# A change to a kernel

A Trainium2 kernel in raw Bass. Each change is traced through the code before it is run; then its result is given, and at the end why.

## The inputs

From the reference program:

~~~python
kernel_name = 'mk_metaformer_d1_conv_nchw256_r4_01f3b1'
~~~

The reference program's inputs, by name, type and shape:

~~~text
x: float32 [8, 64, 32, 32]
L0_conv_Wqkv: float32 [192, 64]
L0_conv_bqkv: float32 [192]
L0_conv_Wout: float32 [64, 64]
L0_conv_bout: float32 [64]
L0_ffn_Wr: float32 [64, 8]
L0_ffn_br: float32 [8]
L0_ffn_W1: float32 [8, 64, 128]
L0_ffn_b1: float32 [8, 128]
L0_ffn_W2: float32 [8, 128, 64]
L0_ffn_b2: float32 [8, 64]
L0_ffn_gamma: float32 [64]
L0_ffn_beta: float32 [64]
~~~

## The kernel

This version passes the check below. Parts that the changes do not touch are left out, as marked.

~~~python
from contextlib import ExitStack
import concourse.bass as bass
from concourse import mybir
from concourse.alu_op_type import AluOpType as ALU
F32 = mybir.dt.float32
F16 = mybir.dt.float16
BF16 = mybir.dt.bfloat16
U32 = mybir.dt.uint32
ACT = mybir.ActivationFunctionType
AX_X = mybir.AxisListType.X
P = 128
B, C, N = 8, 64, 1024
NP = B // 2
CH = N // P
G2 = 2 * CH
HALF = N // 2
HEADS = 8
# ... lines 18 to 24 stand in the diff
_COLS = [("wT", 3 * C + E), ("wvT", C), ("woT", C), ("bk", C), ("b2T", E), ("b1T", E), ("br", E),
         ("bq", 1), ("bv", 1), ("bout", 1), ("gamma", 1), ("beta", 1)]
_CONS = [("ident", P), ("cen2", P), ("cend", P), ("mean2", 32), ("mask", C)]
# ... lines 28 to 34 left out
OFF_W, W_COLS = offsets(_COLS)
OFF_C, C_COLS = offsets(_CONS)
OFF_B, B_COLS = offsets(_CONB)
def build_program(nc, x_tok, x_cha, small, w12, consts, constb, out):
    with ExitStack() as ctx:
        def sb(name, shape, dt=F32):
            return ctx.enter_context(nc.sbuf_tensor(name, shape, dt))
        def sem(name):
            return ctx.enter_context(nc.semaphore(name))
        wsm = sb("wsm", [P, W_COLS])
        cst = sb("cst", [P, C_COLS])
        cstb = sb("cstb", [P, B_COLS], BF16)
        w12_sb = sb("w12_sb", [P, E * F])
        XT = sb("XT", [P, NP, N])
        X = sb("X", [P, NP, N])
        T = sb("T", [P, NP, N])
        UT = sb("UT", [P, NP, CH, P + 2])
        U = sb("U", [P, NP, N])
# ... lines 53 to 57 left out
        H = sb("H", [P, 2, 2, N])
        ZS, V, OUT = U, XT, XT
        wTc = sb("wTc", [P, 3 * C + E])
        wvc = sb("wvc", [P, C])
        bqs = sb("bqs", [P, 1])
        w1hl = sb("w1hl", [P, E, 2, F], F16)
        w2c = sb("w2c", [P, E * C])
        b2c = sb("b2c", [P, E])
        bst = sb("bst", [P, 2, 2 * G2, 6])
        cmp1 = sb("cmp1", [P, 2, 4, 2 * G2])
        rt1 = sb("rt1", [P, 2, 2 * G2])
        Gs = sb("Gs", [P, 2, 2 * (P + 2)])
        p1s = sb("p1s", [P, 2, 2, C])
# ... lines 71 to 77 left out
        MTs = sb("MTs", [P, NP, C])
        bvbd = sb("bvbd", [P, 2])
# ... lines 80 to 87 stand in the diff
        rd = sb("rd", [P, 2, G2])
        R3 = sb("R3", [P, 2, 3, G2], BF16)
        RR = sb("RR", [3 * G2, 2, P], BF16)
        su = sb("su", [P, B])
        sw = sb("sw", [P, B * E])
        ones_m = sb("ones_m", [P, P])
        rout = sb("rout", [P, 4, B * E])
        rx = sb("rx", [P, 2, (E + 1) * B])
        rsm = sb("rsm", [P, 8, B])
        m8 = sb("m8", [P, B, 8])
# ... lines 98 to 105 stand in the diff
            a, b = OFF_W[name]
            return wsm[p0:p1, a:b]
        def cf(name, p0=0, p1=P):
            a, b = OFF_C[name]
            return cst[p0:p1, a:b]
        def cb(name, p0=0, p1=P):
            a, b = OFF_B[name]
            return cstb[p0:p1, a:b]
# ... lines 114 to 117 left out
        WQ, WK, WR = slice(0, C), slice(C, 2 * C), slice(3 * C, 3 * C + E)
        pA = ctx.enter_context(nc.psum_tensor("pA", [P, N], F32))
        pB = ctx.enter_context(nc.psum_tensor("pB", [P, N], F32))
        pC = ctx.enter_context(nc.psum_tensor("pC", [P, N], F32))
        pS = ctx.enter_context(nc.psum_tensor("pS", [P, HALF], F32))
        pM = ctx.enter_context(nc.psum_tensor("pM", [P, HALF], F32))
        ut, cv = pA, pC
        rb = [pC, pA]
        h_ps, y_ps = [pA, pB], pC
# ... lines 127 to 129 left out
            return ap.rearrange("p (l c) -> p l c", l=2)
        ps_g = [q[:, 0:2 * G1] for q in small_bank]
# ... lines 132 to 137 stand in the diff
        ps_rt2 = pB[0:3 * G2, 0:P].bitcast(BF16)
        ps_rt3 = [q[0:3 * G2, 0:P // 2].bitcast(BF16) for q in (pS, pS, pS, pB)]
        rb3 = [[pS[:, :], pS[:, :]]] * (NP - 1) + [[pB[:, HALF:N], pA[:, HALF:N]]]
# ... lines 141 to 157 stand in the diff
            to = slice(b, b + n)
            link(engine.tensor_copy(R3[:, to, 0, :], src))
            engine.tensor_tensor(rd[:, to, :], src, R3[:, to, 0, :], ALU.subtract)
            link(engine.tensor_tensor(R3[:, to, 1, :], src, R3[:, to, 0, :], ALU.subtract))
            engine.tensor_tensor(R3[:, to, 2, :], rd[:, to, :], R3[:, to, 1, :], ALU.subtract).then_inc(done, 1)
        def add_residual(engine, queue, p, h):
            queue.wait_ge(s["vv"], 2 * p + h + 1)
# ... lines 165 to 191 stand in the diff
                    for h in range(2):
                        sp.dma_start(ST[half * C:(half + 1) * C, 2 * p:2 * p + 2, h * HALF:(h + 1) * HALF],
                                     src[h * C:(h + 1) * C, p, :].rearrange("c (b n) -> c b n", b=2)
                                     ).then_inc(s_st[p], 16)
# ... lines 196 to 212 stand in the diff
            def evac_u(p):
                act.wait_ge(s["tb"], p + 1)
                nc.scalar.copy(U[:, p, :], ut[:, :]).then_inc(s["u"], 1)
# ... lines 216 to 221 left out
            def evac_b1(g):
                act.wait_ge(s["b1"], g + 1)
                nc.scalar.copy(B1s[:, g, :, :], ps_b1[g]).then_inc(s["b1s"], 1)
            def evac_mt(g):
                act.wait_ge(s["mt"], g + 1)
                nc.scalar.copy(MTs[:, 2 * g:2 * g + 2, :], ps_mt[g]).then_inc(s["mts"], 1)
            def square_t(p):
                act.wait_ge(s["t"], 2 * p + 2)
                if p >= 2:
                    act.wait_ge(s["row"], p - 1)
                nc.scalar.activation(SQ[:, p % 2, :], T[:, p, :], ACT.Square).then_inc(s_sq[p], 1)
            def evac_rows(p):
# ... lines 234 to 236 left out
                nc.scalar.copy(RW[:, p % 2, :], moment_bank[p % 2][:, :]).then_inc(s["rw"], 1)
            def round_hi(p):
                act.wait_ge(s["uf"], 2 * p + 2)
# ... lines 240 to 300 stand in the diff
                    if n:
                        act.wait_ge(s["zs"], 2 * p + 1)
                    cols = slice(b * HALF, (b + 1) * HALF)
                    nc.scalar.activation(SQ[:, p % 2, cols], y_ps[:, cols], ACT.Square,
                                         bias=c2[:, 2 * p + b:2 * p + b + 1]).then_inc(s["sq3"], 1)
            def evac_rows3(p):
                act.wait_ge(s["row3"], p + 1)
                if p >= 2:
                    act.wait_ge(s["mom3"], p - 1)
                nc.scalar.copy(RW[:, p % 2, 0:HALF // 2], pM[:, 0:HALF // 2]).then_inc(s["rw3"], 1)
            for step in range(TOP * NP):
# ... lines 312 to 326 stand in the diff
            def link(ins):
# ... lines 328 to 337 stand in the diff
                nc.gpsimd.tensor_tensor(LO[:, p, :], UF[:, p, :], HI[:, p, :],
# ... lines 339 to 391 stand in the diff
                if p >= 2:
                    pool.wait_ge(s["rt3"], p - 1)
                else:
                    pool.wait_ge(s["rt"], 2)
                split3(nc.gpsimd, link, p % 2, 1, r3[:, p:p + 1, :], s["s3"])
                if p >= 1:
                    add_residual(nc.gpsimd, pool, p - 1, 0)
# ... lines 399 to 405 stand in the diff
            def link(ins, between=None):
                count[0] += 1
                ins.then_inc(s["dve"], 1)
# ... lines 409 to 432 stand in the diff
            def more_stats():
                for _ in range(1):
                    if done_stats[0] < B * CH:
                        last_stats[0] = token_stats(done_stats[0])
# ... lines 437 to 451 stand in the diff
                link(nc.vector.scalar_tensor_tensor(out=vbs[:, g, 0, :, :], in0=bk, scalar=float(N), in1=ps_vb[g],
                                                    op0=ALU.mult, op1=ALU.add))
# ... lines 454 to 462 left out
            def att_scores(g):
                dve.wait_ge(s["s_ps"], g + 1)
                link(nc.vector.tensor_tensor(sm[:, g, :, :], vbs[:, g, 1, :, :], ps_s[g], ALU.add))
                nc.vector.tensor_reduce(nmx[:, g, :], sm[:, g, :, :], AX_X, ALU.max, negate=True).then_inc(s["sms"], 1)
            def att_probs(g):
                dve.wait_ge(s["exs"], g + 1)
                link(nc.vector.reciprocal(ssum[:, g, 1, :], ssum[:, g, 0, :]))
                nc.vector.tensor_tensor(A[:, g, :, :], Ex[:, g, :, :],
                                        ssum[:, g, 1, :].unsqueeze(2).broadcast_to([P, 2, C]),
                                        ALU.mult).then_inc(s["a_sb"], 1)
            def att_bias(g):
                dve.wait_ge(s["mts"], g + 1)
                nc.vector.tensor_tensor(cbs[:, 4 * g:4 * g + 4], w("bout").broadcast_to([P, 4]), ps_cb[g],
                                        ALU.add).then_inc(s["cbs"], 1)
            def residual1(p, batches=(0, 1)):
                dve.wait_ge(s["cbs"], p // 2 + 1)
                dve.wait_ge(s_x[p], 32)
                for b in batches:
                    cols, i = slice(b * HALF, (b + 1) * HALF), 2 * p + b
                    dve.wait_ge(s["conv"], i + 1)
                    nc.vector.scalar_tensor_tensor(out=T[:, p, cols], in0=cv[:, cols], scalar=cbs[:, i:i + 1],
                                                   in1=X[:, p, cols], op0=ALU.add, op1=ALU.add).then_inc(s["t"], 1)
            def read_moments(p):
                dve.wait_ge(s["mom"], p + 1)
                g, cols = p // 2, slice(p % 2 * G2, (p % 2 + 1) * G2)
                pm = moments_of(moment_bank[p % 2])
                nc.vector.tensor_scalar(by_half(cmp2[:, g, 0, cols]), pm[:, 0], RSQRT ** 0.5 / S_U, None, ALU.mult)
                nc.vector.tensor_scalar(by_half(cmp2[:, g, 1, cols]), pm[:, 1], RSQRT / S_U ** 2,
                                        RSQRT * EPS_T / S_U ** 2, ALU.mult, ALU.add).then_inc(s["red2"], 1)
            def rstd2(g, between=None):
                dve.wait_ge(s["red2"], 2 * (g + 1))
                link(nc.vector.tensor_tensor(cmp2[:, g, 2, :], cmp2[:, g, 0, :], cmp2[:, g, 0, :], ALU.mult))
# ... lines 495 to 502 stand in the diff
                    dve.wait_ge(s["rb"], 2 * g)
                nc.vector.tensor_copy(RR[:, :, :].rearrange("p l n -> p (l n)"), ps_rt2).then_inc(s["rr"], 1)
            def normal2(p):
                dve.wait_ge(s["rb"], p + 1)
                for b in range(2):
                    cols, i = slice(b * HALF, (b + 1) * HALF), 2 * p + b
# ... lines 509 to 511 left out
            for i in range(2 * G2):
                last = token_stats(i)
# ... lines 514 to 544 stand in the diff
                calls[0] += 1
# ... lines 546 to 551 left out
            def rows_between():
                calls[0] += 1
# ... lines 554 to 559 stand in the diff
            normal2(2)
            normal2(3)
            def be(ap):
                return ap.rearrange("p (b e) -> p b e", e=E)
            def over_e(ap):
                return ap.unsqueeze(2).broadcast_to([P, B, E])
# ... lines 566 to 598 left out
            nc.vector.tensor_tensor(be(rx[:, 0, 0:B * E]), be(rout[:, 3, :]),
                                    m8[:, :, 0:1].broadcast_to([P, B, E]), ALU.subtract).then_inc(s["rx2"], 1)
            for i in range(2, B):
# ... lines 602 to 621 stand in the diff
                    if b:
                        dve.wait_ge(s["sq3"], 2 * p + 1)
                    cols, i = slice(b * HALF, (b + 1) * HALF), 2 * p + b
                    nc.vector.tensor_scalar(ZS[:, p, cols], y_ps[:, cols], c2[:, i:i + 1], w("gamma"),
                                            ALU.add, ALU.mult).then_inc(s["zs"], 1)
            def rstd3(p):
                dve.wait_ge(s["mom3"], p + 1)
                pm = moments_of(pM)
                nc.vector.tensor_scalar(by_half(v3[:, p, :]), pm[:, 0], RSQRT, RSQRT * EPS_T, ALU.mult,
                                        ALU.add).then_inc(s["red3"], 1)
                dve.wait_ge(s["red3"], p + 1)
                if p == 0:
# ... lines 634 to 640 stand in the diff
                    dve.wait_ge(s["rb3"], 2 * (p - 1))
                nc.vector.tensor_copy(RR[:, p % 2, :], ps_rt3[p]).then_inc(s["rr3"], 1)
            def scale_z(p, h):
# ... lines 644 to 651 stand in the diff
                if p >= 1:
# ... lines 653 to 658 left out
                if p == NP - 1:
                    dve.wait_ge(s["pow3"], NP)
# ... lines 661 to 671 stand in the diff
            mm = nc.tensor.matmul
            def half(ap, b):
                return ap[b * C:(b + 1) * C]
            def gram(p):
                g, l = p // 2, p % 2
# ... lines 677 to 688 stand in the diff
                    last = nc.tensor.transpose(ut[:, j * P:(j + 1) * P], UT[:, p, j, 1:P + 1], cf("ident"))
                last.then_inc(s["tb"], 1)
            def att_p1(g):
                pe.wait_ge(s["gs"], g + 1)
                for l in range(2):
                    for b in range(2):
                        c0 = l * G1 + 1 + b * C
                        mm(half(ps_p1[g][:, l, :], b), half(Gs[:, g, c0:c0 + C], b), half(wTc[:, WK], b),
                           start=True, stop=True)
                        last = mm(half(ps_vb[g][:, l, :], b), half(Gs[:, g, l * G1:l * G1 + 1], b).broadcast_to([C, C]),
                                  half(wTc[:, WK], b), start=True, stop=True)
                last.then_inc(s["p1"], 1)
# ... lines 701 to 707 left out
            def att_b1(g):
                pe.wait_ge(s["a_sb"], g + 1)
                for l in range(2):
                    for b in range(2):
                        last = mm(half(ps_b1[g][:, l, :], b), half(A[:, g, l, :], b), half(w("woT"), b),
                                  start=True, stop=True)
                last.then_inc(s["b1"], 1)
# ... lines 715 to 745 left out
                    last = nc.tensor.transpose(bank[:, k * P:(k + 1) * P], rw[:, k * P:(k + 1) * P], cf("ident"))
# ... lines 747 to 757 left out
            def turn(dst, l):
                return nc.tensor.transpose(dst, R3[:, l, :, :].rearrange("p k g -> p (k g)"), cb("identb"))
# ... lines 760 to 765 stand in the diff
                    last = turn(ps_rt2[:, l * P:(l + 1) * P], l)
                last.then_inc(s["rt"], 1)
# ... lines 768 to 787 left out
            def centre_w2(experts):
                for e in experts:
                    last = mm(ps_w2[:, e * C:(e + 1) * C], w12_sb[C:P, e * F:(e + 1) * F], cf("cend", C, P)[:, 0:C],
# ... lines 791 to 850 stand in the diff
            columns2(3)
# ... lines 852 to 860 left out
            keep_awake(5)
# ... lines 862 to 894 stand in the diff
                    pe.wait_ge(s["sq3"], 2 * p)
# ... lines 896 to 925 left out
            def turn3(p):
                pe.wait_ge(s["s3"], p + 1)
                if 1 <= p < NP - 1:
# ... lines 929 to 935 stand in the diff
                    up(step)
                if step > TOP * NP and odd and q + 1 < NP:
# ... lines 938 to 942 left out
                def between():
# ... lines 944 to 957 left out
def kernel(x, L0_conv_Wqkv, L0_conv_bqkv, L0_conv_Wout, L0_conv_bout, L0_ffn_Wr, L0_ffn_br, L0_ffn_W1, L0_ffn_b1,
# ... lines 959 to 978 left out
    small = np.ascontiguousarray(np.concatenate([parts[n] for n, _ in _COLS], axis=1))
# ... lines 980 to 982 left out
    x_tok = np.ascontiguousarray(np.asarray(x).reshape(NP, 2, C, CH, P).transpose(4, 0, 3, 1, 2).reshape(P, NP, N))
    x_cha = np.ascontiguousarray(np.asarray(x).reshape(NP, P, N).transpose(1, 0, 2))
# ... lines 985 to 995 left out
    sel = np.zeros((P, CH, P), np.float32)
# ... lines 997 to 1006 left out
    args = [nc.dram_tensor(n, a.shape, mybir.dt.from_np(a.dtype), kind="ExternalInput").ap()
            for n, a in arrays.items()]
    args.append(nc.dram_tensor("out_dram", (P, NP, N), F32, kind="ExternalOutput").ap())
# ... lines 1010 to 1013 left out
~~~

## The check

Each version is built for the chip and then run in the instruction-level simulator with its race detector on. The run must end, and the outputs must be finite and agree with the reference within bounds. A version can fail by a data race, a semaphore race, a deadlock, NaN or inf, wrong values, a read of memory that it has not written, or a refusal by the build. The simulator fills memory that was never written with NaN and refuses most reads of bytes that still belong to an earlier tile.

## Change 1, to the kernel above

~~~diff
--- before.py
+++ after.py
@@ -18,7 +18,8 @@
 D = C // HEADS
 E, F = 8, 128
 TOP = 2
-RSQRT = (8 / 3) ** 2
+RSQRT = 13.314428630185905
+RS_A0, RS_A1, RS_A2, RS_A3 = -3.0727744284785232, 1.6324990948619877, 2.8033168883754556, 4.4108093219280375
 CAPACITY = float(-(-(B * N * 5 // 4) // E))
 EPS_C, EPS_T = 1e-6, 1e-5
 S_U, S_W = 16.0, 64.0
@@ -80,8 +81,7 @@
         cbs = sb("cbs", [P, B])
         RW = sb("RW", [P, 2, HALF])
         cmp2 = sb("cmp2", [P, 2, 4, 2 * G2])
-        seed = sb("seed", [P, 2 * G2], U32)
-        nwt = sb("nwt", [P, 2, 2 * G2])
+        nwt = sb("nwt", [P, 3, 2 * G2])
         r2 = sb("r2", [P, NP, G2])
         v3 = sb("v3", [P, NP, G2])
         r3 = sb("r3", [P, NP, G2])
@@ -98,8 +98,12 @@
         i8 = sb("i8", [P, B, 8], U32)
         wk = sb("wk", [P, B, TOP])
         w2g = sb("w2g", [P, 2, 2, TOP, C])
-        b1g = sb("b1g", [P, 2, 2, TOP])
-        b2g = sb("b2g", [P, 2, 2, TOP])
+        iota = sb("iota", [P, E])
+        i8f = sb("i8f", [P, TOP, B])
+        hot = sb("hot", [P, TOP, B * E])
+        hb = sb("hb", [P, 3, B * E])
+        b1s = sb("b1s", [P, TOP, B])
+        wz = sb("wz", [P, HALF], BF16)
         c2 = sb("c2", [P, B])
         gtab = sb("gtab", [P, 1])
         def w(name, p0=0, p1=P):
@@ -132,6 +136,7 @@
         ps_p1 = [pair_view(q[:, 260:388]) for q in small_bank]
         ps_vb = [pair_view(q[:, 0:128]) for q in small_bank]
         ps_s = [pair_view(q[:, 128:256]) for q in small_bank]
+        ps_aw = pB[:, 0:HALF]
         ps_b1, ps_mt, ps_cb = ps_p1, ps_vb, [q[:, 388:392] for q in small_bank]
         moment_bank = [pM, pS]
         ps_w2 = pB[:, HALF:N]
@@ -141,17 +146,17 @@
         ps_lg, ps_wr = pS[:, 0:B * E], pS[:, B * E:B * E + E]
         s_cst, s_cstb, s_wsm, s_w12 = sem("s_cst"), sem("s_cstb"), sem("s_wsm"), sem("s_w12")
         s_xt = [sem(f"s_xt{p}") for p in range(NP)]
-        s_xt_first = sem("s_xt_first")
+        s_xh = [[sem(f"s_xh{p}{h}") for h in range(2)] for p in range(2)]
         s_x = [sem(f"s_x{p}") for p in range(NP)]
         s_ut = [sem(f"s_ut{p}") for p in range(NP)]
         s_fin = [sem(f"s_fin{i}") for i in range(2 * NP)]
         s_sq = [sem(f"s_squared{p}") for p in range(NP)]
         s_st = [sem(f"s_st{p}") for p in range(NP)]
         s_out = [sem(f"s_out{p}") for p in range(NP)]
-        names = ("ones onesm wrp sw bvz bvd wcp wcv gram gs tb u p1 p1s s_ps sms exs a_sb b1 b1s mt mts cbs conv t "
+        names = ("ones wz iota onesm wrp sw bvz bvd wcp wcv gram gs tb u p1 p1s s_ps sms exs a_sb b1 b1s mt mts cbs conv t "
                  "row rw mom pow1 pow2 red2 r3 rt rr rb uf hi lo w1p w1h w1l w2p w2v lg rexp1 rexp2 "
                  "half_tanh rx1 rx2 rx3 wkd top "
-                 "g1 g2 c2d mm1 gelu mm2 zs sq3 row3 rw3 mom3 red3 pow3 s3 rt3 rr3 rb3 vv tbeta dve pool").split()
+                 "g2 b1d c2d mm1 gelu mm2 zs sq3 row3 rw3 mom3 red3 pow3 s3 rt3 rr3 rb3 vv tbeta dve pool").split()
         s = {n: sem("s_" + n) for n in names}
         block = ctx.enter_context(nc.Block())
         def split3(engine, link, b, n, src, done):
@@ -165,27 +170,17 @@
             queue.wait_ge(s["tbeta"], p + 1)
             cols = slice(h * HALF, (h + 1) * HALF)
             engine.tensor_tensor(OUT[:, p, cols], V[:, p, cols], T[:, p, cols], ALU.add).then_inc(s_fin[2 * p + h], 1)
-        def scale_tokens(engine, queue, p):
-            g, l = p // 2, p % 2
-            queue.wait_ge(s["pow1"], g + 1)
-            queue.wait_ge(s["ones"], 1)
-            engine.tensor_tensor(
-                UT[:, p, :, 1:P + 1].rearrange("p j (b c) -> p j b c", b=2),
-                XT[:, p, :].rearrange("p (j b c) -> p j b c", b=2, c=C),
-                rt1[:, g, l * G2:(l + 1) * G2].rearrange("p (j b) -> p j b", b=2).unsqueeze(3)
-                .broadcast_to([P, CH, 2, C]), ALU.mult).then_inc(s_ut[p], 1)
         @block.sync
         def _(sp):
-            sp.dma_start(XT[:, 0, 0:HALF], x_tok[:, 0, 0:HALF]).then_inc(s_xt_first, 16)
-            sp.dma_start(XT[:, 1, :], x_tok[:, 1, :]).then_inc(s_xt[1], 16)
+            for p in range(2):
+                sp.dma_start(XT[:, p, 0:HALF], x_tok[:, p, 0:HALF]).then_inc(s_xh[p][0], 16)
+            sp.dma_start(wsm[:, :], small).then_inc(s_wsm, 16)
             for p in range(2, NP):
                 sp.dma_start(XT[:, p, :], x_tok[:, p, :]).then_inc(s_xt[p], 16)
-            sp.dma_start(wsm[:, :], small).then_inc(s_wsm, 16)
             for p in range(NP):
                 for b in range(2):
-                    sp.dma_start(X[:, p, b * HALF:(b + 1) * HALF],
-                                 x_cha[b * C:(b + 1) * C, p, :].rearrange("c (h n) -> h c n", h=2)
-                                 ).then_inc(s_x[p], 16)
+                    sp.dma_start(X[0:C, p, b * HALF:(b + 1) * HALF],
+                                 x_cha[b * C:(b + 1) * C, p, 0:HALF]).then_inc(s_x[p], 16)
             for p in range(NP):
                 for half, src, done in ((0, HI, s["hi"]), (1, LO, s["lo"])):
                     sp.wait_ge(done, p + 1)
@@ -196,17 +191,22 @@
             for p in range(NP):
                 for b in range(2):
                     sp.wait_ge(s_fin[2 * p + b], 1)
-                    sp.dma_start(out[b * C:(b + 1) * C, p, :].rearrange("c (h n) -> h c n", h=2),
-                                 OUT[:, p, b * HALF:(b + 1) * HALF]
-                                 ).then_inc(s_out[p], 16)
+                    for h in range(2 if p < NP - 1 else 1):
+                        sp.dma_start(out[b * C:(b + 1) * C, p, h * HALF:(h + 1) * HALF],
+                                     OUT[h * C:(h + 1) * C, p, b * HALF:(b + 1) * HALF]).then_inc(s_out[p], 16)
             for p in range(NP):
-                sp.wait_ge(s_out[p], 32)
+                sp.wait_ge(s_out[p], 64)
         @block.scalar
         def _(act):
-            act.dma_start(XT[:, 0, HALF:N], x_tok[:, 0, HALF:N]).then_inc(s_xt[0], 16)
+            for p in range(2):
+                act.dma_start(XT[:, p, HALF:N], x_tok[:, p, HALF:N]).then_inc(s_xh[p][1], 16)
             act.dma_start(cst[:, :], consts).then_inc(s_cst, 16)
             act.dma_start(w12_sb[:, :], w12).then_inc(s_w12, 16)
             act.dma_start(cstb[:, :], constb).then_inc(s_cstb, 16)
+            for p in range(NP):
+                for b in range(2):
+                    act.dma_start(X[C:P, p, b * HALF:(b + 1) * HALF],
+                                  x_cha[b * C:(b + 1) * C, p, HALF:N]).then_inc(s_x[p], 16)
             def evac_gram(g):
                 act.wait_ge(s["gram"], g + 1)
                 nc.scalar.copy(Gs[:, g, :], ps_g[g]).then_inc(s["gs"], 1)
@@ -240,61 +240,68 @@
                 nc.scalar.copy(HI[:, p, :], UF[:, p, :]).then_inc(s["hi"], 1)
             def add_beta(p):
                 nc.scalar.activation(T[:, p, :], T[:, p, :], ACT.Identity, bias=w("beta")).then_inc(s["tbeta"], 1)
-            act.wait_ge(s["w1p"], 1)
-            nc.scalar.mul(w1hl[:, :, 0, :], pC[:, :].rearrange("p (e f) -> p e f", e=E), S_W).then_inc(s["w1h"], 1)
             act.wait_ge(s["wcp"], 1)
-            nc.scalar.mul(wTc[:, WQ], pS[:, 0:C], D ** -0.5)
-            nc.scalar.copy(wTc[:, C:3 * C + E], pS[:, C:3 * C + E])
+            nc.scalar.mul(wTc[:, WQ], ps_aw[:, 0:C], D ** -0.5)
+            nc.scalar.copy(wTc[:, C:3 * C + E], ps_aw[:, C:3 * C + E])
             nc.scalar.mul(bqs[:, :], w("bq"), D ** -0.5)
-            nc.scalar.copy(b2c[:, :], pS[:, 260:260 + E])
-            nc.scalar.copy(wvc[:, :], pS[:, 300:300 + C]).then_inc(s["wcv"], 1)
+            nc.scalar.copy(b2c[:, :], ps_aw[:, 260:260 + E])
+            nc.scalar.copy(wvc[:, :], ps_aw[:, 300:300 + C]).then_inc(s["wcv"], 1)
             act.wait_ge(s["bvz"], 1)
             act.wait_ge(s_wsm, 16)
             for b in range(2):
                 nc.scalar.copy(bvbd[b * C:(b + 1) * C, b:b + 1], w("bv", b * C, (b + 1) * C)).then_inc(s["bvd"], 1)
+            act.wait_ge(s["w1p"], 1)
+            nc.scalar.mul(w1hl[:, :, 0, :], pC[:, :].rearrange("p (e f) -> p e f", e=E), S_W).then_inc(s["w1h"], 1)
             evac_gram(0)
             evac_u(0)
             evac_u(1)
             softmax_exp(0)
+            evac_gram(1)
             evac_b1(0)
+            evac_u(2)
             evac_mt(0)
-            evac_u(2)
-            evac_gram(1)
-            square_t(0)
             evac_u(3)
             softmax_exp(1)
+            square_t(0)
+            evac_b1(1)
+            evac_mt(1)
             evac_rows(0)
-            evac_b1(1)
+            act.wait_ge(s["w2p"], 2)
+            nc.scalar.copy(w2c[:, :], ps_w2).then_inc(s["w2v"], 1)
             evac_rows(1)
-            evac_mt(1)
             square_t(2)
             square_t(3)
             evac_rows(2)
             evac_rows(3)
-            act.wait_ge(s["w2p"], 2)
-            nc.scalar.copy(w2c[:, :], ps_w2).then_inc(s["w2v"], 1)
             for p in range(NP):
                 round_hi(p)
-            for n, src, dst in ((1, rout[:, 1, :], rout[:, 2, :]), (2, rx[:, 0, :], rx[:, 1, :])):
-                act.wait_ge(s[f"rx{n}"], 1)
-                nc.scalar.activation(dst, src, ACT.Exp).then_inc(s[f"rexp{n}"], 1)
-                if n == 1:
-                    add_beta(0)
-                    add_beta(1)
+            act.wait_ge(s["rx1"], 1)
+            nc.scalar.activation(rout[:, 2, :], rout[:, 1, :], ACT.Exp).then_inc(s["rexp1"], 1)
             nc.scalar.activation(gtab[:, :], w("bout"), ACT.Gelu)
-            act.wait_ge(s["rx3"], 1)
-            nc.scalar.activation(rsm[:, 7, :], rsm[:, 6, :], ACT.Tanh, scale=0.5).then_inc(s["half_tanh"], 1)
+            act.wait_ge(s["rx2"], 1)
+            nc.scalar.activation(rx[:, 1, :], rx[:, 0, :], ACT.Tanh, scale=0.5).then_inc(s["rexp2"], 1)
+            def half_tanh():
+                act.wait_ge(s["rx3"], 1)
+                nc.scalar.activation(rsm[:, 7, :], rsm[:, 6, :], ACT.Tanh, scale=0.5).then_inc(s["half_tanh"], 1)
+            def first_expert(k, b):
+                act.wait_ge(s["top"], 1)
+                return nc.scalar.value_load(i8[0:1, b, k:k + 1], min_val=0, max_val=E - 1)
+            def gelu_bias(p, k, b):
+                if p == 0:
+                    return w("b1T")[:, bass.ds(first_expert(k, b), 1)]
+                act.wait_ge(s["b1d"], k + 1)
+                return b1s[:, k, 2 * p + b:2 * p + b + 1]
             def gelu(p, k, b):
                 step = TOP * p + k
+                bias = gelu_bias(p, k, b)
                 act.wait_ge(s["mm1"], 2 * step + b + 1)
                 if step >= 2:
                     act.wait_ge(s["mm2"], step - 1)
-                nc.scalar.activation(H[:, step % 2, b, :], h_ps[b][:, :], ACT.Gelu,
-                                     bias=b1g[:, p % 2, b, k:k + 1],
+                nc.scalar.activation(H[:, step % 2, b, :], h_ps[b][:, :], ACT.Gelu, bias=bias,
                                      scale=1.0 / (S_U * S_W)).then_inc(s["gelu"], 1)
             def square_z(p):
                 act.wait_ge(s["mm2"], TOP * (p + 1))
-                act.wait_ge(s["c2d"], p + 1)
+                act.wait_ge(s["c2d"], 1)
                 if p >= 2:
                     act.wait_ge(s["row3"], p - 1)
                 for n, b in enumerate((1, 0)):
@@ -312,15 +319,20 @@
                 p, k = step // TOP, step % TOP
                 if k == 1 and p >= 1:
                     square_z(p - 1)
-                act.wait_ge(s["g1"], 2 * (step + 1))
                 gelu(p, k, 0)
                 if k == 1 and p >= 1:
                     evac_rows3(p - 1)
+                if step == 0:
+                    half_tanh()
                 gelu(p, k, 1)
-                if k == 0 and p >= 2:
+                if k == 0:
                     add_beta(p)
             square_z(NP - 1)
             evac_rows3(NP - 1)
+            for b in range(2):
+                act.wait_ge(s_fin[2 * NP - 2 + b], 1)
+                act.dma_start(out[b * C:(b + 1) * C, NP - 1, HALF:N],
+                              OUT[C:P, NP - 1, b * HALF:(b + 1) * HALF]).then_inc(s_out[NP - 1], 16)
         @block.gpsimd
         def _(pool):
             count = [0]
@@ -328,10 +340,9 @@
                 count[0] += 1
                 ins.then_inc(s["pool"], 1)
                 pool.wait_ge(s["pool"], count[0])
+            nc.gpsimd.memset(wz[:, :], 1.0).then_inc(s["wz"], 1)
             nc.gpsimd.memset(UT[:, :, :, 0:P + 2:P + 1], 1.0).then_inc(s["ones"], 1)
             nc.gpsimd.memset(bvbd[:, :], 0.0).then_inc(s["bvz"], 1)
-            def scale1(p):
-                scale_tokens(nc.gpsimd, pool, p)
             def low(p):
                 pool.wait_ge(s["uf"], 2 * p + 2)
                 pool.wait_ge(s["hi"], p + 1)
@@ -339,53 +350,39 @@
                                         ALU.subtract).then_inc(s["lo"], 1)
             def split_group(g):
                 pool.wait_ge(s["pow2"], g + 1)
-                if g >= 1:
-                    pool.wait_ge(s["rt"], g)
                 split3(nc.gpsimd, link, 0, 2, r2[:, 2 * g:2 * g + 2, :], s["r3"])
-            def gather_b1(p):
+            def load_experts(p):
+                pool.wait_ge(s["top"], 1 if p == 0 else 2)
+                return [[nc.gpsimd.value_load(i8[0:1, 2 * p + b, k:k + 1], min_val=0, max_val=E - 1)
+                         for b in range(2)] for k in range(TOP)]
+            def gather_w2(p, experts):
                 if p >= 2:
-                    pool.wait_ge(s["gelu"], 2 * TOP * (p - 1))
-                regs = []
-                if p <= 1:
-                    pool.wait_ge(s["top"], 1 + p)
+                    pool.wait_ge(s["mm2"], TOP * (p - 1))
                 for k in range(TOP):
                     for b in range(2):
-                        e = nc.gpsimd.value_load(i8[0:1, 2 * p + b, k:k + 1], min_val=0, max_val=E - 1)
-                        regs.append(e)
-                        nc.gpsimd.tensor_copy(b1g[:, p % 2, b, k:k + 1],
-                                              w("b1T")[:, bass.ds(e, 1)]).then_inc(s["g1"], 1)
-                return regs
-            def gather_w2(p, regs):
-                if p >= 2:
-                    pool.wait_ge(s["mm2"], TOP * (p - 1))
-                    pool.wait_ge(s["c2d"], p - 1)
-                for k in range(TOP):
-                    for b in range(2):
-                        e, wrep = regs[2 * k + b], wk[:, 2 * p + b, k:k + 1]
-                        nc.gpsimd.tensor_tensor(b2g[:, p % 2, b, k:k + 1], b2c[:, bass.ds(e, 1)], wrep, ALU.mult)
-                        nc.gpsimd.tensor_tensor(w2g[:, p % 2, b, k, :], w2c[:, bass.ds(e * C, C)],
-                                                wrep.broadcast_to([P, C]), ALU.mult).then_inc(s["g2"], 1)
+                        nc.gpsimd.tensor_tensor(w2g[:, p % 2, b, k, :], w2c[:, bass.ds(experts[k][b] * C, C)],
+                                                wk[:, 2 * p + b, k:k + 1].broadcast_to([P, C]),
+                                                ALU.mult).then_inc(s["g2"], 1)
             nc.gpsimd.memset(ones_m[:, :], 1.0).then_inc(s["onesm"], 1)
-            scale1(1)
-            scale1(2)
-            scale1(3)
+            for e in range(E):
+                nc.gpsimd.memset(iota[:, e:e + 1], float(e)).then_inc(s["iota"], 1)
             pool.wait_ge(s["t"], 4)
             nc.gpsimd.tensor_tensor(SQ[:, 1, :], T[:, 1, :], T[:, 1, :], ALU.mult).then_inc(s_sq[1], 1)
             split_group(0)
-            split_group(1)
+            pool.wait_ge(s["r3"], 2)
             low(0)
             low(1)
-            pool.wait_ge(s["w1l"], 1)
             pool.wait_ge(s["w2v"], 1)
-            regs = gather_b1(0)
+            experts = load_experts(0)
             pool.wait_ge(s["wkd"], 1)
-            gather_w2(0, regs)
-            gather_w2(1, gather_b1(1))
+            gather_w2(0, experts)
+            gather_w2(1, load_experts(1))
+            pool.wait_ge(s["c2d"], 1)
             low(2)
             low(3)
             for p in range(NP):
                 if p + 2 < NP:
-                    gather_w2(p + 2, gather_b1(p + 2))
+                    gather_w2(p + 2, load_experts(p + 2))
                 if p == NP - 1:
                     break
                 pool.wait_ge(s["pow3"], p + 1)
@@ -399,7 +396,6 @@
                     add_residual(nc.gpsimd, pool, p - 1, 1)
             add_residual(nc.gpsimd, pool, NP - 2, 0)
             add_residual(nc.gpsimd, pool, NP - 2, 1)
-            add_residual(nc.gpsimd, pool, NP - 1, 0)
         @block.vector
         def _(dve):
             count = [0]
@@ -409,24 +405,25 @@
                 if between:
                     between()
                 dve.wait_ge(s["dve"], count[0])
-            def rsqrt(v, y, t, q, out, done, between=None):
-                link(nc.vector.tensor_scalar(q, v.bitcast(U32), 1, None, ALU.logical_shift_right), between)
-                link(nc.vector.tensor_scalar(y.bitcast(U32), q, -1.0, float(0x5F3759DF), ALU.mult, ALU.add), between)
+            def rsqrt(v, m, out, done, between=None):
+                y, t, q = (nwt[:, i, 0:m] for i in range(3))
+                link(nc.vector.tensor_scalar(y.bitcast(U32), v.bitcast(U32), -0.5, float(0x5F3759DF), ALU.mult,
+                                             ALU.add), between)
                 link(nc.vector.tensor_tensor(t, y, y, ALU.mult), between)
                 link(nc.vector.tensor_tensor(t, t, v, ALU.mult), between)
-                link(nc.vector.scalar_tensor_tensor(out=t, in0=t, scalar=-10.0 / 3.0, in1=t, op0=ALU.add,
+                link(nc.vector.scalar_tensor_tensor(out=q, in0=t, scalar=RS_A0, in1=t, op0=ALU.add,
                                                     op1=ALU.mult), between)
-                link(nc.vector.scalar_tensor_tensor(out=y, in0=t, scalar=5.0, in1=y, op0=ALU.add, op1=ALU.mult), between)
-                link(nc.vector.scalar_tensor_tensor(out=t, in0=y, scalar=-0.5 * (3 / 8) ** 2, in1=y, op0=ALU.mult,
+                link(nc.vector.scalar_tensor_tensor(out=t, in0=q, scalar=RS_A2, in1=t, op0=ALU.add,
+                                                    op1=ALU.add), between)
+                link(nc.vector.scalar_tensor_tensor(out=t, in0=q, scalar=RS_A1, in1=t, op0=ALU.add,
                                                     op1=ALU.mult), between)
-                link(nc.vector.tensor_tensor(t, t, v, ALU.mult), between)
-                nc.vector.scalar_tensor_tensor(out=out, in0=t, scalar=1.5, in1=y, op0=ALU.add,
+                nc.vector.scalar_tensor_tensor(out=out, in0=t, scalar=RS_A3, in1=y, op0=ALU.add,
                                                op1=ALU.mult).then_inc(done, 1)
             def token_stats(i):
                 p, g = i // G2, i % G2
-                if i == 0:
-                    dve.wait_ge(s_xt_first, 16)
-                if i == G2 // 2 or (p and g == 0):
+                if p < 2 and g % (G2 // 2) == 0:
+                    dve.wait_ge(s_xh[p][g // (G2 // 2)], 16)
+                if p >= 2 and g == 0:
                     dve.wait_ge(s_xt[p], 16)
                 return nc.vector.bn_stats(bst[:, p // 2, i % (2 * G2), :], XT[:, p, g * C:(g + 1) * C])
             done_stats, last_stats = [0], [None]
@@ -437,15 +434,24 @@
                         done_stats[0] += 1
             def variance1(g, between=None):
                 me, ve, mo, vo = (bst[:, g, :, i] for i in (1, 2, 4, 5))
-                nc.vector.tensor_tensor(cmp1[:, g, 1, :], ve, vo, ALU.add)
+                nc.vector.scalar_tensor_tensor(out=cmp1[:, g, 1, :], in0=ve, scalar=C * EPS_C, in1=vo, op0=ALU.add,
+                                               op1=ALU.add)
                 link(nc.vector.tensor_tensor(cmp1[:, g, 0, :], me, mo, ALU.subtract), between)
-                link(nc.vector.tensor_tensor(cmp1[:, g, 2, :], cmp1[:, g, 0, :], cmp1[:, g, 0, :], ALU.mult), between)
-                link(nc.vector.scalar_tensor_tensor(out=cmp1[:, g, 1, :], in0=cmp1[:, g, 2, :], scalar=C / 4.0,
-                                                    in1=cmp1[:, g, 1, :], op0=ALU.mult, op1=ALU.add), between)
-                link(nc.vector.tensor_scalar(cmp1[:, g, 3, :], cmp1[:, g, 1, :], RSQRT / C, RSQRT * EPS_C, ALU.mult,
-                                             ALU.add), between)
+                link(nc.vector.scalar_tensor_tensor(out=cmp1[:, g, 2, :], in0=cmp1[:, g, 0, :], scalar=RSQRT / 4.0,
+                                                    in1=cmp1[:, g, 0, :], op0=ALU.mult, op1=ALU.mult), between)
+                link(nc.vector.scalar_tensor_tensor(out=cmp1[:, g, 3, :], in0=cmp1[:, g, 1, :], scalar=RSQRT / C,
+                                                    in1=cmp1[:, g, 2, :], op0=ALU.mult, op1=ALU.add), between)
             def scale1(p):
-                scale_tokens(nc.vector, dve, p)
+                g, l = p // 2, p % 2
+                dve.wait_ge(s["pow1"], g + 1)
+                dve.wait_ge(s["ones"], 1)
+                for j0 in (0, CH // 2):
+                    j1 = j0 + CH // 2
+                    nc.vector.tensor_tensor(
+                        UT[:, p, j0:j1, 1:P + 1].rearrange("p j (b c) -> p j b c", b=2),
+                        XT[:, p, j0 * P:j1 * P].rearrange("p (j b c) -> p j b c", b=2, c=C),
+                        rt1[:, g, l * G2 + 2 * j0:l * G2 + 2 * j1].rearrange("p (j b) -> p j b", b=2).unsqueeze(3)
+                        .broadcast_to([P, CH // 2, 2, C]), ALU.mult).then_inc(s_ut[p], 1)
             def att_p1(g):
                 dve.wait_ge(s["p1"], g + 1)
                 bk = w("bk").unsqueeze(1).broadcast_to([P, 2, C])
@@ -495,8 +501,7 @@
                 link(nc.vector.tensor_tensor(cmp2[:, g, 3, :], cmp2[:, g, 1, :], cmp2[:, g, 2, :], ALU.subtract))
                 if g >= 1:
                     dve.wait_ge(s["pow2"], g)
-                rsqrt(cmp2[:, g, 3, :], nwt[:, 0, :], nwt[:, 1, :], seed[:, :],
-                      r2[:, 2 * g:2 * g + 2, :].rearrange("p l g -> p (l g)"), s["pow2"], between)
+                rsqrt(cmp2[:, g, 3, :], 2 * G2, r2[:, 2 * g:2 * g + 2, :].rearrange("p l g -> p (l g)"), s["pow2"], between)
             def rows2(g):
                 dve.wait_ge(s["rt"], g + 1)
                 if g >= 1:
@@ -514,31 +519,34 @@
                 done_stats[0] += 1
             link(last)
             variance1(0, more_stats)
-            rsqrt(cmp1[:, 0, 3, :], nwt[:, 0, :], nwt[:, 1, :], seed[:, :], rt1[:, 0, :], s["pow1"], more_stats)
+            rsqrt(cmp1[:, 0, 3, :], 2 * G2, rt1[:, 0, :], s["pow1"], more_stats)
             scale1(0)
+            scale1(1)
             while done_stats[0] < B * CH:
                 more_stats()
             link(last_stats[0])
             variance1(1)
-            rsqrt(cmp1[:, 1, 3, :], nwt[:, 0, :], nwt[:, 1, :], seed[:, :], rt1[:, 1, :], s["pow1"])
+            rsqrt(cmp1[:, 1, 3, :], 2 * G2, rt1[:, 1, :], s["pow1"])
             att_p1(0)
+            scale1(2)
             att_scores(0)
+            scale1(3)
+            att_probs(0)
             dve.wait_ge(s["w1p"], 1)
             dve.wait_ge(s["w1h"], 1)
             nc.vector.scalar_tensor_tensor(out=w1hl[:, :, 1, :], in0=pC[:, :].rearrange("p (e f) -> p e f", e=E),
                                            scalar=S_W, in1=w1hl[:, :, 0, :], op0=ALU.mult,
                                            op1=ALU.subtract).then_inc(s["w1l"], 1)
-            att_probs(0)
+            att_p1(1)
             att_bias(0)
             residual1(0)
+            att_scores(1)
             residual1(1, [0])
-            att_p1(1)
+            att_probs(1)
             residual1(1, [1])
-            att_scores(1)
-            att_probs(1)
-            read_moments(0)
             att_bias(1)
             residual1(2)
+            read_moments(0)
             read_moments(1)
             calls = [0]
             def residual_between():
@@ -554,6 +562,9 @@
                 if calls[0] == 1:
                     rows2(0)
             rstd2(1, rows_between)
+            dve.wait_ge(s["pow2"], 2)
+            dve.wait_ge(s["rt"], 1)
+            split3(nc.vector, link, 0, 2, r2[:, 2:4, :], s["r3"])
             normal2(0)
             rows2(1)
             normal2(1)
@@ -602,20 +613,41 @@
                 last = indices(i)
             last.then_inc(s["top"], 1)
             dve.wait_ge(s["rexp2"], 1)
-            nc.vector.tensor_scalar(rsm[:, 2, :], rx[:, 1, B * E:], 1.0, None, ALU.subtract)
+            link(nc.vector.tensor_scalar(rx[:, 0, :], rx[:, 1, :], -1.0, 1.0, ALU.mult, ALU.add))
+            link(nc.vector.reciprocal(rx[:, 1, :], rx[:, 0, :]))
             link(nc.vector.reduce_sum(rsm[:, 0, :], be(rx[:, 1, 0:B * E]), AX_X))
-            link(nc.vector.reciprocal(rsm[:, 1, :], rsm[:, 0, :]))
-            nc.vector.tensor_tensor(rsm[:, 6, :], rsm[:, 2, :], rsm[:, 1, :], ALU.mult).then_inc(s["rx3"], 1)
+            link(nc.vector.tensor_scalar(rsm[:, 1, :], rsm[:, 0, :], E / 2.0, None, ALU.subtract))
+            link(nc.vector.reciprocal(rsm[:, 2, :], rsm[:, 1, :]))
+            nc.vector.scalar_tensor_tensor(out=rsm[:, 6, :], in0=rx[:, 1, B * E:], scalar=1.0, in1=rsm[:, 2, :],
+                                           op0=ALU.subtract, op1=ALU.mult).then_inc(s["rx3"], 1)
             dve.wait_ge(s["half_tanh"], 1)
             nc.vector.tensor_scalar(wk[:, :, 0], rsm[:, 7, :], -0.5, 0.5, ALU.mult, ALU.add)
             nc.vector.tensor_scalar(wk[:, :, 1], rsm[:, 7, :], 0.5, 0.5, ALU.mult, ALU.add).then_inc(s["wkd"], 1)
-            def bias2(p):
-                dve.wait_ge(s["g2"], 2 * TOP * (p + 1))
-                for b in range(2):
-                    last = nc.vector.tensor_tensor(c2[:, 2 * p + b:2 * p + b + 1], b2g[:, p % 2, b, 0:1],
-                                                   b2g[:, p % 2, b, 1:2], ALU.add)
-                last.then_inc(s["c2d"], 1)
-                dve.wait_ge(s["c2d"], p + 1)
+            dve.wait_ge(s["top"], 2)
+            dve.wait_ge(s["iota"], E)
+            for k in range(TOP):
+                last = nc.vector.tensor_copy(i8f[:, k, :], i8[:, :, k])
+            link(last)
+            for k in range(TOP):
+                last = nc.vector.tensor_tensor(be(hot[:, k, :]), iota[:, :].unsqueeze(1).broadcast_to([P, B, E]),
+                                               over_e(i8f[:, k, :]), ALU.is_equal)
+            link(last)
+            for k in range(TOP):
+                last = nc.vector.tensor_tensor(be(hb[:, k, :]), be(hot[:, k, :]),
+                                               w("b1T").unsqueeze(1).broadcast_to([P, B, E]), ALU.mult)
+            link(last)
+            for k in range(TOP):
+                nc.vector.reduce_sum(b1s[:, k, :], be(hb[:, k, :]), AX_X).then_inc(s["b1d"], 1)
+            dve.wait_ge(s["wkd"], 1)
+            dve.wait_ge(s["b1d"], TOP)
+            for k in range(TOP):
+                last = nc.vector.tensor_tensor(be(hb[:, k, :]), be(hot[:, k, :]), over_e(wk[:, :, k]), ALU.mult)
+            link(last)
+            link(nc.vector.tensor_tensor(hb[:, 2, :], hb[:, 0, :], hb[:, 1, :], ALU.add))
+            link(nc.vector.tensor_tensor(be(hb[:, 0, :]), be(hb[:, 2, :]),
+                                         b2c[:, :].unsqueeze(1).broadcast_to([P, B, E]), ALU.mult))
+            nc.vector.reduce_sum(c2[:, :], be(hb[:, 0, :]), AX_X).then_inc(s["c2d"], 1)
+            dve.wait_ge(s["c2d"], 1)
             def evac_z(p):
                 dve.wait_ge(s["mm2"], TOP * (p + 1))
                 for b in range(2):
@@ -634,7 +666,7 @@
                     dve.wait_ge(s["pow2"], 2)
                 else:
                     dve.wait_ge(s["pow3"], p)
-                rsqrt(v3[:, p, :], nwt[:, 0, 0:G2], nwt[:, 1, 0:G2], seed[:, 0:G2], r3[:, p, :], s["pow3"])
+                rsqrt(v3[:, p, :], G2, r3[:, p, :], s["pow3"])
             def rows3(p):
                 dve.wait_ge(s["rt3"], p + 1)
                 if p >= 2:
@@ -644,8 +676,6 @@
                 dve.wait_ge(s["rb3"], 2 * p + h + 1)
                 cols = slice(h * HALF, (h + 1) * HALF)
                 nc.vector.tensor_tensor(V[:, p, cols], ZS[:, p, cols], rb3[p][h], ALU.mult).then_inc(s["vv"], 1)
-            bias2(0)
-            bias2(1)
             for p in range(NP):
                 if p < NP - 1:
                     evac_z(p)
@@ -661,11 +691,10 @@
                     dve.wait_ge(s["rt3"], NP - 2)
                     split3(nc.vector, link, p % 2, 1, r3[:, p:p + 1, :], s["s3"])
                 rows3(p)
-                if p + 2 < NP:
-                    bias2(p + 2)
             scale_z(NP - 2, 1)
             scale_z(NP - 1, 0)
             scale_z(NP - 1, 1)
+            add_residual(nc.vector, dve, NP - 1, 0)
             add_residual(nc.vector, dve, NP - 1, 1)
         @block.tensor
         def _(pe):
@@ -677,12 +706,14 @@
                 pe.wait_ge(s["ones"], 1)
                 pe.wait_ge(s_ut[p], 1)
                 for j in range(CH):
+                    if j == CH // 2:
+                        pe.wait_ge(s_ut[p], 2)
                     last = mm(ps_g[g][:, l * G1:(l + 1) * G1], UT[:, p, j, 1:P + 1], UT[:, p, j, :],
                               start=(j == 0), stop=(j == CH - 1))
                 if l:
                     last.then_inc(s["gram"], 1)
             def transpose_u(p):
-                pe.wait_ge(s_ut[p], 1)
+                pe.wait_ge(s_ut[p], 2)
                 if p >= 1:
                     pe.wait_ge(s["u"], p)
                 for j in range(CH):
@@ -760,6 +791,7 @@
             def turn2(g):
                 pe.wait_ge(s["r3"], g + 1)
                 pe.wait_ge(s["cbs"], 2)
+                pe.wait_ge(s_cstb, 16)
                 if g >= 1:
                     pe.wait_ge(s["rr"], g)
                 for l in range(2):
@@ -791,60 +823,54 @@
                               start=True, stop=True)
                 last.then_inc(s["w2p"], 1)
             def warm_up(n):
+                pe.wait_ge(s["wz"], 1)
                 for _ in range(n):
-                    mm(pM[:, 0:480], cf("ident"), cst[:, 0:480], start=True, stop=True)
-            def keep_awake(n, bank=None):
-                if bank is None:
-                    pe.wait_ge(s["w2v"], 1)
-                    bank = ps_w2
-                else:
-                    pe.wait_ge(s["u"], NP)
+                    mm(pM[:, :], wz[:, 0:P], wz[:, :], start=True, stop=True)
+            def keep_awake(n):
+                pe.wait_ge(s["w2v"], 1)
                 for _ in range(n):
-                    mm(bank, cb("identb"), cb("sel")[:, 0:HALF], start=True, stop=True)
+                    mm(ps_w2, cb("identb"), cb("sel")[:, 0:HALF], start=True, stop=True)
+            warm_up(13)
             pe.wait_ge(s_cst, 16)
-            warm_up(2)
+            pe.wait_ge(s_wsm, 16)
+            mm(ps_aw[:, 0:3 * C + E], cf("cen2"), w("wT"), start=True, stop=True)
+            mm(ps_aw[:, 260:260 + E], cf("cen2"), w("b2T"), start=True, stop=True)
+            for b in range(2):
+                last = mm(half(ps_aw[:, 300:300 + C], b), half(w("wvT"), b), half(cf("cend"), b)[:, 0:C],
+                          start=True, stop=True)
+            last.then_inc(s["wcp"], 1)
             pe.wait_ge(s_w12, 16)
             for h in range(2):
                 last = mm(pC[:, h * HALF:(h + 1) * HALF], cf("cend", 0, C), w12_sb[0:C, h * HALF:(h + 1) * HALF],
                           start=True, stop=True)
             last.then_inc(s["w1p"], 1)
-            pe.wait_ge(s_wsm, 16)
-            mm(pS[:, 0:3 * C + E], cf("cen2"), w("wT"), start=True, stop=True)
-            mm(pS[:, 260:260 + E], cf("cen2"), w("b2T"), start=True, stop=True)
-            for b in range(2):
-                last = mm(half(pS[:, 300:300 + C], b), half(w("wvT"), b), half(cf("cend"), b)[:, 0:C],
-                          start=True, stop=True)
-            last.then_inc(s["wcp"], 1)
-            warm_up(1)
-            pe.wait_ge(s["wcv"], 1)
-            pe.wait_ge(s_cstb, 16)
             gram(0)
             gram(1)
             transpose_u(0)
+            pe.wait_ge(s["wcv"], 1)
             att_p1(0)
             transpose_u(1)
             att_s(0)
+            centre_w2(range(0, E // 2))
             gram(2)
+            gram(3)
             att_b1(0)
             transpose_u(2)
+            att_p1(1)
             att_mt(0)
-            centre_w2(range(0, E // 2))
             conv(0)
-            gram(3)
-            conv(1)
-            att_p1(1)
             transpose_u(3)
             att_s(1)
+            conv(1)
+            centre_w2(range(E // 2, E))
+            att_b1(1)
             rows2(0)
-            keep_awake(5, pA[:, 0:HALF])
-            att_b1(1)
+            att_mt(1)
             rows2(1)
-            att_mt(1)
+            conv(2)
             columns2(0)
-            conv(2)
             columns2(1)
             conv(3)
-            centre_w2(range(E // 2, E))
             rows2(2)
             rows2(3)
             columns2(2)
@@ -862,33 +888,35 @@
             pe.wait_ge(s["sw"], 1)
             pe.wait_ge(s["onesm"], 1)
             mm(ps_lg, ones_m[:, :], sw[:, :], start=True, stop=True).then_inc(s["lg"], 1)
-            keep_awake(18)
+            keep_awake(10)
             pe.wait_ge(s["w1l"], 1)
             chosen = {}
-            def load_experts(step):
+            def load_expert(step, b):
                 p, k = step // TOP, step % TOP
                 if step <= TOP:
                     pe.wait_ge(s["top"], 1 + step // TOP)
-                chosen[step] = [nc.tensor.value_load(i8[0:1, 2 * p + b, k:k + 1], min_val=0, max_val=E - 1)
-                                for b in range(2)]
+                chosen[step, b] = nc.tensor.value_load(i8[0:1, 2 * p + b, k:k + 1], min_val=0, max_val=E - 1)
             def up(step):
                 p, k = step // TOP, step % TOP
                 if k == 0:
                     pe.wait_ge(s_st[p], 64)
-                experts = chosen.pop(step)
                 w1 = w1hl[:, :, :, :].rearrange("p e a f -> p (e a f)")
                 for b in range(2):
+                    if step == 0:
+                        load_expert(0, b)
+                    expert = chosen.pop((step, b))
                     if step >= 1:
                         pe.wait_ge(s["gelu"], 2 * (step - 1) + b + 1)
                     for a in range(2):
                         for h in range(2):
                             cols = slice(h * HALF, (h + 1) * HALF)
-                            last = mm(h_ps[b][:, cols], w1[:, bass.ds(experts[b] * 2 * F + a * F, F)],
+                            last = mm(h_ps[b][:, cols], w1[:, bass.ds(expert * 2 * F + a * F, F)],
                                       ST[:, 2 * p + b, cols],
                                       start=(a == 0), stop=(a == 1))
                     last.then_inc(s["mm1"], 1)
                 if step + 1 < TOP * NP:
-                    load_experts(step + 1)
+                    for b in range(2):
+                        load_expert(step + 1, b)
             def residual3(p):
                 if p >= 1:
                     pe.wait_ge(s["zs"], 2 * p)
@@ -929,7 +957,6 @@
                     pe.wait_ge(s["vv"], 2 * p)
                 turn(ps_rt3[p], p % 2).then_inc(s["rt3"], 1)
             residual3(0)
-            load_experts(0)
             for step in range(TOP * NP + 4):
                 q, odd = (step - 5) // TOP, step % TOP
                 if step < TOP * NP:
~~~

### Trace

1. Hunks in order.
- Constants: RSQRT changes, RS_A0 to RS_A3 are added.
- Buffers: `seed` dropped, `nwt` gets 3 rows; `iota`, `i8f`, `hot`, `hb`, `b1s`, `wz` added; `b1g`, `b2g` dropped.
- PSUM: `ps_aw = pB[:, 0:HALF]`.
- Semaphores: `s_xh[p][h]` replaces `s_xt_first`; `wz`, `iota`, `b1d` added; `g1` dropped.
- SP: XT half loads, X loads narrowed to partitions 0:C, output split by h, final wait 64.
- ACT: XT second halves, X loads for C:P, evacuation order, Tanh router, gelu bias, last output DMAs.
- Pool: scaling and b1 gather removed, `wz` and `iota` memsets added, one split group left.
- DVE: new rsqrt, `variance1`, two-part `scale1`, attention order, one-hot biases, last residual.
- PE: `s_ut` waits, warm-up on `wz`, weights into `ps_aw`, reordered attention, `load_expert`.

2. Is the new rsqrt right? With t = y²v near 1, q = (t - 3.0728)t = -2.0728. Then (q + 2.8033) + t = 1.7305, and (q + 1.6325) = -0.4403; the product is -0.7619. Adding 4.4108 gives 3.6489, whose square is 13.3144, the new RSQRT. The scale cancels. In `variance1`, (ve + C·EPS_C + vo)·RSQRT/C + RSQRT/4·d² equals the old expression.

3. Does the first rsqrt instruction, which now writes y at once, overwrite what the previous call still reads? After pow1 = 1, `scale1(0)` waits for pow1. After pow1 = 2, `scale1(2)` waits for it. `rstd2(1)` has `dve.wait_ge(s["pow2"], g)`; `rstd3` waits for pow2 at 2 or pow3 at p. Every reuse follows a completion.

4. XT loads. For p = 0, g = 0 waits `s_xh[0][0]`, g = 8 waits `s_xh[0][1]`; p = 1 is the same; p = 2 and 3 wait `s_xt[p]` at 16. Each of these semaphores has one DMA, and 16 is its full count. Stats total 64: 32 before, 3 + 6 in the `between` calls, 23 in the loop, so `link(last_stats[0])` tags a fresh instruction.

5. `scale1` increments `s_ut[p]` to 1 after j = 0..3 and to 2 after j = 4..7. `gram` waits 1, then 2 at j = 4; `transpose_u` waits 2. Both increments come from one in-order engine, so each value names one increment.

6. X loads. The SP loop issues, per p, b = 0 and 1:
`sp.dma_start(X[0:C, p, ...], ...).then_inc(s_x[p], 16)`, two DMAs, 32.
The ACT loop issues, per p, b = 0 and 1:
`act.dma_start(X[C:P, p, ...], ...).then_inc(s_x[p], 16)`, two more, 32.
So `s_x[p]` ends at 64. The consumer is `residual1`: `dve.wait_ge(s_x[p], 32)`. The diff does not touch that line. Formerly two DMAs made 32, a full count. Now 32 is half.

7. Does another wait close it? `residual1(0)` reads `in1=X[:, p, cols]` over all 128 partitions. Its waits are cbs, `s_x[0]` at 32 and conv. cbs and conv descend from gram, u and mts, which come from XT, UT and weights, with no X in any printed link. ACT only issues its X DMAs before its evacuations; issue is not landing. The Trainium skill's "DMA: Bandwidth & Descriptors" states that issuing engines share the 16 DMA engines, that completion is not FIFO, and that in-flight DMAs sharing one semaphore can fill each other's counts. Hence 32 can be met by both SP DMAs, both ACT DMAs, or partial shares of all four. With p = 0, b = 0, partitions 64:128 may still be on their way. The same holds for p = 1, 2, 3. This wait is met by different sets of increments, and the remaining increments are unordered with it. It also leaves the X read unordered with the missing writes.

8. Contrast the output semaphore. For p < 3, SP issues 2×2 DMAs, 64. For p = 3, SP issues 2 and ACT issues 2, 64. `sp.wait_ge(s_out[p], 64)` is the full count. That accounting was updated; `s_x` was not.

9. pC. `w1l` reads pC on DVE and now follows `att_probs(0)`, whose a_sb formerly came after it. `conv(0)` writes `cv = pC`. No printed PE wait before `conv(0)` follows w1l in the new order; the body of `conv` is left out, so whether it waits for w1l is undecided.

10. `ps_aw` in pB: columns 0:200, 260:268, 300:364 all fit one bank, and each matmul is a single start/stop. ACT evacuates before wcv. The next use of that half is `ps_g[1]` in `gram(2)`, after `pe.wait_ge(s["wcv"], 1)`. `wz` is written by Pool and waited on before `warm_up(13)`; its 512 columns fit pM.

11. R3: Pool splits group 0 and increments r3 to 1. DVE splits group 1 only after `dve.wait_ge(s["rt"], 1)`, which follows turn2(0)'s r3 wait. The increments on r3 are ordered, and `rd` and R3 are reused safely.

12. Is there a cycle over `half_tanh`? It sits after `gelu(0, 0, 0)`, which needs mm1 = 1. PE's `up(0)` needs top and ST, not wkd. DVE issues top and rx3 without needing gelu. The wkd-to-g2-to-mm2 chain then opens. `b1d` reaches 2 and its ACT waiter comes at p = 1. No cycle appears.

13. One-hot: `iota` is waited at 8, `hb` and `hot` are linked between steps, and `c2` is a 64-element reduction to 8. The tanh form, 2/(1 - tanh(x/2)) = e^x + 1, explains subtracting E/2 = 4 after the sum, so the ratio holds.

14. Ranking. The certain fault is the half-count wait of steps 6 and 7, independent of unseen lines. It exists first as an ambiguous semaphore wait at `residual1(0)`; the unordered X read comes right behind it, and a possible pC race is undecided. The forecast is a semaphore race on `s_x`, with a data race as the nearest alternative.

Verdict before the run: it fails with a semaphore race (chance of passing: 5 in 100).

### Result

The version failed with a semaphore race.

~~~text
SemaphoreRace: DVE (I-865) waits for semaphore $112 s_x0 >= 32, which can be met by SP (I-57) (incremented it to 16), Activation (I-122) (incremented it to 32) and also by SP (I-58) (incremented it to 48), Activation (I-123) (incremented it to 64): on hardware the wait may pass after either.
~~~

## Trying a fix

Steps 6 and 7 found it. The message's `s_x0` is `s_x[0]`: SP (I-57) and Activation (I-122) make 32, SP (I-58) and Activation (I-123) make 64. `residual1` needs all four, so its one wait must ask for 64, which also mends p = 1 to 3.

~~~diff
--- before.py
+++ after.py
@@ -483,5 +483,5 @@
             def residual1(p, batches=(0, 1)):
                 dve.wait_ge(s["cbs"], p // 2 + 1)
-                dve.wait_ge(s_x[p], 32)
+                dve.wait_ge(s_x[p], 64)
                 for b in batches:
                     cols, i = slice(b * HALF, (b + 1) * HALF), 2 * p + b
~~~

Each `s_x[p]` receives exactly four increments of 16, two from SP and two from ACT, so 64 can be met in one way only and orders every write of X before the read. None of the four DMAs waits on DVE, so no deadlock follows. The remaining risk is the pC question: `conv(0)` on PE against the `w1l` instruction, now behind `att_probs(0)`. The left-out body of `conv` likely orders it. Chance of passing: 86 in 100.

The patched version passed the check.

The run confirms the forecast: with the wait at 64 neither the semaphore race nor a race on pC was reported; the patched version was not run on a chip. The patch cures the fault and keeps the split loads. "`residual1` needs all four" is too wide for `residual1(1, [0])`, which reads batch 0 alone and now waits for both, as before the change. On `conv` the forecast guessed at left-out lines.

## Why change 1 failed

A wait for a count is sound when the count is the full sum of the increments it counts and no increment outside them can help to reach it. An increment that it did not count and that could stand in for a counted one is safe only if it is ordered after the wait or after the counted ones, and here the loads issued from two queues, with no wait between them, have neither order. Before the change only two DMAs fed the semaphore, so 32 was the full count.

The fault could also give wrong values on a chip. The Trainium skill's "DMA: Bandwidth & Descriptors" says that completion is not FIFO per issuing engine and that DMAs in flight on one semaphore can fill each other's count. `residual1` could then read X bytes not yet landed (not run).

The trace in hindsight. Steps 6 and 7 decided it and hold. Step 8 recounts correctly: `s_out` reaches 64 for every p, the last pair included (two from SP, two from ACT).

Step 9 rested on the left-out body of `conv`: whether `conv(0)` may write pC before `w1l` has read it. The patched version keeps that order and passes, so the simulator found no race there; for a chip this is not run. Step 7 also leans on unseen lines when it traces the ancestry of conv, but the message confirms the finding.

To carry over. When a load is split into more DMAs or spread over a second queue on the same semaphore, recount 16 times the number of DMAs and compare it with every wait on that semaphore, including waits in code that the change leaves alone.
